# A change to a kernel

A Trainium2 kernel in raw Bass. Each change is traced through the code before it is run; then its result is given, and at the end why.

## The inputs

From the reference program:

~~~python
kernel_name = 'mk_adaln_d1_jaxref_r8_f7d8bc'
~~~

The reference program's inputs, by name, type and shape:

~~~text
L0_attn_x: float32 [16, 512, 128]
L0_attn_Win: float32 [128, 256]
L0_attn_bin_: float32 [256]
L0_attn_Bp: float32 [256, 16]
L0_attn_Cp: float32 [16, 256]
L0_attn_Dp: float32 [256]
L0_attn_Wout: float32 [256, 128]
L0_attn_bout: float32 [128]
L0_ffn_Wr: float32 [128, 8]
L0_ffn_br: float32 [8]
L0_ffn_W1: float32 [8, 128, 512]
L0_ffn_b1: float32 [8, 512]
L0_ffn_g1: float32 [8, 512]
L0_ffn_be1: float32 [8, 512]
L0_ffn_W2: float32 [8, 512, 128]
L0_ffn_b2: float32 [8, 128]
L0_ffn_g2: float32 [8, 128]
L0_ffn_be2: float32 [8, 128]
L0_c: float32 [16, 128]
L0_wmod: float32 [128, 768]
~~~

## The kernel

This version passes the check below. Parts that the changes do not touch are left out, as marked.

~~~python
from contextlib import ExitStack
import concourse.bass as bass
from concourse import mybir
def adaln_ssm_moe_kernel(nc, x_in, win_in, bin_in, bp_in, cp_in, dp_in, wout_in, bout_in, wr_in, br_in,
                         w1_in, b1_in, g1_in, be1_in, w2_in, b2_in, g2_in, be2_in, c_in, wmod_in, out):
    F32, F32R, BF16 = mybir.dt.float32, mybir.dt.float32r, mybir.dt.bfloat16
    I32, U32 = mybir.dt.int32, mybir.dt.uint32
    ALU = mybir.AluOpType
    ACT = mybir.ActivationFunctionType
    AX = mybir.AxisListType.X
    B, L, D = x_in.shape
    P = 128
    J = L // P
    T = B * L
    NT = T // P
    DI, NS = bp_in.shape
    CI = DI // P
    E, _, F = w1_in.shape
    CF = F // P
    TOPK = 2
    EPS = 1e-5
    DECAY = 0.9
    REGION = T + P
    EXPERT_TILES = TOPK * NT + E - 1
    SPARE = E * REGION
    NSPARE = EXPERT_TILES - TOPK * NT
    TAGS = 2
    ROW = TAGS + D
    TOKEN, EXPERT, H = slice(0, 1), slice(1, 2), slice(TAGS, TAGS + D)
    LOGITS = slice(TAGS + D, TAGS + D + E)
    NOWHERE = 65536.0
    ROUND1_BATCHES = 4
    GROUP_ENDS = (ROUND1_BATCHES, 7, 10, 13, 14, 15, 16)
# ... lines 34 to 39 left out
    rows_d = nc.dram_tensor("expert_rows", (SPARE + NSPARE * P, ROW), F32, kind="Internal").ap()
    results_d = nc.dram_tensor("expert_results", (TOPK * T, D), F32, kind="Internal").ap()
    results_v = results_d.rearrange("(n p k) d -> p n (k d)", p=P, k=TOPK)
    sums_d = nc.dram_tensor("column_sums", (2, E, D), F32, kind="Internal").ap()
    shifts_d = nc.dram_tensor("expert_shifts", (E, 3 * D), F32, kind="Internal").ap()
    gates_d = nc.dram_tensor("gate_b_rows", (1, B * D), F32, kind="Internal").ap()
    with ExitStack() as ctx:
        def sb(name, shape, dt=F32):
            return ctx.enter_context(nc.sbuf_tensor(name, shape, dt))
        def sem(name):
            return ctx.enter_context(nc.semaphore(name))
        bank = [ctx.enter_context(nc.psum_tensor(f"bank{n}", [P, 512], F32)) for n in range(8)]
        X = sb("X", [P, NT, D])
# ... lines 53 to 55 left out
        SLOTS = 8
# ... lines 57 to 73 left out
        RESULTS = 8
# ... lines 75 to 96 left out
        WIDE = P + E
        ident_wr = sb("ident_wr", [P, WIDE])
        ident, wr = ident_wr[:, 0:P], ident_wr[:, P:WIDE]
        before = sb("before", [P, P], BF16)
# ... lines 101 to 107 left out
        token_i = sb("token_i", [P, NT], I32)
        token = sb("token", [P, NT])
        padding = sb("padding", [P, ROW])
        lead = sb("lead", [P, NT])
# ... lines 112 to 131 left out
        RING = 6
        rows_ring = sb("rows_ring", [P, RING, J, TAGS + WIDE])
        rows = [rows_ring[:, k, :, :] for k in range(RING)]
        last_rows = rows_ring[:, RING - 1, :, :].rearrange("p j r -> p (j r)")
        cp = last_rows[0:NS, 0:DI]
        g1r, be1r = [last_rows[0:E * CF, DI + n * P:DI + (n + 1) * P] for n in range(2)]
        offs = rows_ring[:, RING - 2, 0, 0:P].bitcast(I32)
        logit = [sb(f"logit_{q}", [P, J, E]) for q in range(2)]
        best = sb("best", [P, NT, 8])
        besti = [sb(f"besti_{q}", [P, J, 8], U32) for q in range(2)]
        hot = [sb(f"hot_{q}", [P, J, TOPK, E]) for q in range(2)]
        hots = [sb(f"hots_{q}", [P, J + 1, E], BF16) for q in range(2)]
        region = sb("region", [P, E], BF16)
        placed = [sb(f"placed_{q}", [P, J, TOPK, E]) for q in range(2)]
        slot = [sb(f"slot_{k}", [P, J, TOPK], I32) for k in range(RING)]
        GROUPS = len(GROUP_ENDS)
        EE = GROUPS * E
# ... lines 149 to 171 left out
        DEPTH = 3
# ... lines 173 to 184 left out
        VS = 8
        vs = [wmod[:, (2 + n) * D:(3 + n) * D] for n in range(4)] + [win[:, n * D:(n + 1) * D] for n in range(2)] + [sb(f"vs_{n}", [P, D])[:] for n in range(6, VS)]
        second_gains = [t[0:E, :] for t in vs[VS - 2:]]
        TARGETS = 32
        target = [sb(f"target_{n}", [P, 1], I32) for n in range(TARGETS)]
        gate = sb("gate", [P, TOPK, NT])
        ACC = slice(WIDE, WIDE + J * E)
        COUNTS = slice(WIDE + J * E, WIDE + J * E + E)
        TABLE = WIDE + J * E + E
# ... lines 194 to 198 left out
        EARLY_TURN = 6
        EARLY = EXPERT_TILES // 8 + 1 - EARLY_TURN
        FIRST_COMBINED, LAST_PIECE = 53, EXPERT_TILES + 1
        GB_PARTS = 4
        LAST = B - 1
        HALF = J // 2
        LAST_SHIFTED = EXPERT_TILES - 5
        EARLY_H = 2
        def tiles_for(b):
            return GROUP_ENDS[[b < end for end in GROUP_ENDS].index(True)] * J * TOPK + E - 1
        def piece_tile(b, j):
            return FIRST_COMBINED + (b * J + j) * (LAST_PIECE - FIRST_COMBINED) // (EARLY * J - 1)
        def pieces_at(i):
            return [(b, j) for b in range(EARLY) for j in range(J) if piece_tile(b, j) == i]
        assert all(tiles_for(b) + 14 <= piece_tile(b, 0) for b in range(EARLY))
        WIDE_UNTIL = 32
# ... lines 215 to 220 left out
        def ring(i):
            return i % (2 * SLOTS) if i < WIDE_UNTIL else i % SLOTS
        def result_count(i):
            return 16 * (i // RESULTS + 1)
        def shift_lane(i):
            return ring(i) // 2 if i < WIDE_UNTIL else ring(i)
        def shift_uses(i):
            until = i // 2 * 2 + 2 if i < WIDE_UNTIL else i + 1
            return sum(shift_lane(m) == shift_lane(i) for m in range(until))
        def last_user(i):
            return max((m for m in range(i) if ring(m) == ring(i)), default=None)
# ... lines 232 to 241 left out
        TURNED = EARLY - 1
# ... lines 243 to 247 left out
        XL = B // 2
# ... lines 249 to 262 left out
        (n1_ready, t1_done, h1T_ready, xi0_done, xi1_done, xi0_ready, xi1_ready, z_done,
         scan_ready, mix_ready, mix_done) = [sem(n) for n in (
             "n1_ready", "t1_done", "h1T_ready", "xi0_done", "xi1_done", "xi0_ready", "xi1_ready", "z_done",
             "scan_ready", "mix_ready", "mix_done")]
        (x1_ready, n2_ready, t2_done, h2T_ready, back_done, rows_ready, logit_ready, best_ready,
         besti_ready, hot_ready, hots_ready, carry_ready, rank_done, placed_ready, slot_ready,
         ids_ready) = [sem(n) for n in (
             "x1_ready", "n2_ready", "t2_done", "h2T_ready", "back_done", "rows_ready", "logit_ready",
             "best_ready", "besti_ready", "hot_ready", "hots_ready", "carry_ready", "rank_done",
             "placed_ready", "slot_ready", "ids_ready")]
        mv_ready, ve_ready, guess_ready, nm_ready = [sem(n) for n in ("mv_ready", "ve_ready", "guess_ready", "nm_ready")]
        newton = [[sem(f"{what}{n}_ready") for what in ("sq", "hv", "rs")] for n in range(2)]
        cube_ready = sem("cube_ready")
        stats_ready, first_stats_ready, first_mv_ready = sem("stats_ready"), sem("first_stats_ready"), sem("first_mv_ready")
        ROW_LANES = 6
        rows_stored = [sem(f"row_group_stored{m}") for m in range(ROW_LANES)]
        sums_done, sums_copied, sums_stored, sums_loaded, w2_ready = (
            sem("sums_done"), sem("sums_copied"), sem("sums_stored"), sem("sums_loaded"), sem("w2_ready"))
# ... lines 281 to 301 left out
        def on(i, n):
            return not isinstance(i, int) or 0 <= i < n
        FIRST1, LAST1 = -2, B + 2
        SUMS_FROM, W2_FROM, W2_PIECES = 2, 12, 5
        SPLIT_FROM = 3
# ... lines 307 to 311 left out
        TURN = 8
        FIRST2, LAST2 = 0, EXPERT_TILES + 6
        assert E == B // 2
        def row_groups(batches, m):
            return 16 * len(range(m, batches * J * TOPK, ROW_LANES))
        def norms(s):
            return slice(0 if on(s - 3, EXPERT_TILES) else 1, 2 if on(s - 6, EXPERT_TILES) else 1)
        def run(step, first):
            for s in range(first, LAST1 + 1):
                step(s, s % 2, s // 2, s % RING)
        def run_tiles(step):
            for s in range(FIRST2, LAST2 + 1):
                step(s, s % TURN)
        def wide(ap):
            return ap.rearrange("p (o d) -> p o d", o=1)
        def tiles(b):
            return bass.ds(b * J, J)
        @block.sync
        def _(sp):
            sp.dma_start(c_sb[:], c_in).then_inc(c_loaded, 16)
            NX = NT // XL
# ... lines 333 to 347 left out
            def load_x(n):
                sp.dma_start(X[:, n * NX:(n + 1) * NX, :], x_v[:, n * NX:(n + 1) * NX, :]).then_inc(x_loaded[n], 16)
            def load_w1(n):
                sp.dma_start(w1_raw[:, n * W1E:(n + 1) * W1E, :], w1_in[n * W1E:(n + 1) * W1E].rearrange("e p f -> p e f")).then_inc(w1_loaded, 16)
# ... lines 352 to 386 left out
            AT_ONCE = 4
            row_of, expert_of = {}, {}
            def load_row_numbers(i):
                ids = range(i, min(i + AT_ONCE, EXPERT_TILES))
                _, values = nc.values_load_multi_w_load_instructions(
                    tile_row[0:1, i:ids[-1] + 1], engines=(mybir.EngineType.SP,), min_val=0, max_val=SPARE + (NSPARE - 1) * P,
                    skip_runtime_bounds_check_because="cut off at the first and the last row where the table is written")
                row_of.update(zip(ids, values))
            def load_expert_numbers(i):
                ids = range(i, min(i + AT_ONCE, EXPERT_TILES))
                _, values = nc.values_load_multi_w_load_instructions(
                    experts[0:1, i:ids[-1] + 1], engines=(mybir.EngineType.SP,), min_val=0, max_val=E - 1,
                    skip_runtime_bounds_check_because="a count of experts, cut off at E - 1")
                expert_of.update(zip(ids, values))
            for n in range(0, SLOTS, AT_ONCE):
                load_row_numbers(n)
            def rows_of_batches(count):
                for m in range(ROW_LANES):
                    sp.wait_ge(rows_stored[m], row_groups(count, m))
            rows_of_batches(ROUND1_BATCHES)
            def load_rows(i, n):
                sp.dma_start(hrow[n], rows_d[bass.ds(row_of[i], P), :]).then_inc(hrow_loaded[n], 16)
            SHIFT_LAG = SLOTS - 2
            def load_shifts(i):
                if i % AT_ONCE == 0:
                    load_expert_numbers(i)
                if i == SLOTS:
                    sp.wait_ge(b1_stored, 32)
                if last_user(i) is not None:
                    sp.wait_ge(y_ready, last_user(i) + 1)
                sp.dma_start(shift_rows[ring(i)], shifts_d[bass.ds(expert_of[i], 1), :].broadcast_to([P, 3 * D])).then_inc(shifts_loaded[shift_lane(i)], 16)
            def load_next(i):
                if i % AT_ONCE == 0:
                    load_row_numbers(i)
                sp.wait_ge(t3_done, i + 1 - SLOTS)
                sp.wait_ge(target_ready, i + 1 - SLOTS)
                load_rows(i, i % SLOTS)
                load_shifts(i - SHIFT_LAG)
# ... lines 425 to 429 left out
            def store_padding(e):
                if e == 0:
                    sp.wait_ge(counts_ready, 1)
                if e % AT_ONCE == 0:
                    _, values = nc.values_load_multi_w_load_instructions(
                        cnt_i[0:1, GROUPS - 1, e:e + AT_ONCE], engines=(mybir.EngineType.SP,), min_val=0, max_val=T)
                    count_of.update(zip(range(e, e + AT_ONCE), values))
                sp.dma_start(rows_d[bass.ds(count_of[e] + e * REGION, P), :], padding[:]).then_inc(padding_stored, 16)
            PADDED_AT = ROUND1 - E
# ... lines 439 to 442 left out
            FIRST_BATCHES = GROUP_ENDS[2]
            LAST_ROWS = FIRST_BATCHES * J * TOPK - E + 1
            sp.wait_ge(table_ready, 2)
            rows_of_batches(FIRST_BATCHES)
            def results_of(tiles_stored):
                for i in range(tiles_stored - RESULTS, tiles_stored):
                    sp.wait_ge(results_stored[i % RESULTS], result_count(i))
            def load_early(b):
                if b == 0 or tiles_for(b) > tiles_for(b - 1):
                    results_of(tiles_for(b))
                if b >= 2:
                    sp.wait_ge(early_sum_ready, (b - 1) * J)
                sp.dma_start(early01[b % 2], results_v[:, tiles(b), :]).then_inc(early_loaded[b % 2], 16)
            def store_early(b):
                sp.wait_ge(early_out_ready, (b + 1) * J)
                sp.dma_start(out_v[:, tiles(b), :], X[:, tiles(b), :]).then_inc(out_stored, 16)
            def load_gb(n):
                part = slice(n * B // GB_PARTS, (n + 1) * B // GB_PARTS)
                if n == 0:
                    sp.wait_ge(gb_stored, 16)
                    sp.wait_ge(w2_ready, W2_STEPS)
                sp.dma_start(gb_rows[:, part, :], gates_d.rearrange("o (b d) -> o b d", b=B)[:, part, :].broadcast_to(
                    [P, B // GB_PARTS, D])).then_inc(gb_loaded, 16)
            GB_AT = {ROUND1 + 6 + 2 * n: n for n in range(GB_PARTS)}
            STORED_AT = {piece_tile(b, 0) + 23: b for b in range(EARLY - 2)}
            LOADED_AT = {piece_tile(b, 0) + 1: b for b in range(EARLY)}
# ... lines 469 to 474 left out
                if i in GB_AT:
                    load_gb(GB_AT[i])
                if i in LOADED_AT:
                    load_early(LOADED_AT[i])
                if i in STORED_AT:
                    store_early(STORED_AT[i])
            for b in range(EARLY - 2):
                if piece_tile(b, 0) + 23 >= EXPERT_TILES:
                    store_early(b)
            def load_late(b):
                results_of(tiles_for(b))
                sp.dma_start(late01[b], results_v[:, tiles(b), :]).then_inc(late_loaded[b], 16)
            sp.wait_ge(early_sum_ready, (EARLY - 1) * J)
            load_late(11)
            for n in range(EXPERT_TILES - SHIFT_LAG, EXPERT_TILES):
                load_shifts(n)
            load_late(12)
            load_late(13)
            load_late(14)
            store_early(EARLY - 2)
            results_of(EXPERT_TILES)
            sp.wait_ge(y_done, EXPERT_TILES)
            sp.dma_start(late01[LAST][:, 0:HALF, :], results_v[:, LAST * J:LAST * J + HALF, :]).then_inc(late_loaded[LAST], 16)
            sp.dma_start(late01[LAST][:, HALF:J, :], results_v[:, LAST * J + HALF:B * J, :]).then_inc(last_half_loaded, 16)
            def store_late(b):
                sp.wait_ge(late_out_ready, b - TURNED + 1)
                sp.dma_start(out_v[:, tiles(b), :], X[:, tiles(b), :]).then_inc(out_stored, 16)
            def store_last(h):
                sp.wait_ge(last_out_ready, h + 1)
                half = slice(LAST * J + h * HALF, LAST * J + (h + 1) * HALF)
                sp.dma_start(out_v[:, half, :], X[:, half, :]).then_inc(out_stored, 16)
            for b in range(TURNED, LAST - 2):
                store_late(b)
            store_last(0)
            for b in range(LAST - 2, LAST):
                store_late(b)
            store_last(1)
            sp.wait_ge(out_stored, 16 * (B + 1))
        @block.gpsimd
        def _(pool):
            nc.gpsimd.iota(offs[:], pattern=[[1, P]], base=0, channel_multiplier=-1).then_inc(pool_consts, 1)
            nc.gpsimd.iota(iota_ei[:], pattern=[[1, E]], base=0, channel_multiplier=0).then_inc(pool_consts, 1)
            nc.gpsimd.iota(token_i[:], pattern=[[TOPK * P, NT]], base=0, channel_multiplier=TOPK).then_inc(pool_consts, 1)
            nc.gpsimd.memset(decay[:], DECAY).then_inc(pool_consts, 1)
            nc.gpsimd.memset(ones[:], 1.0).then_inc(pool_consts, 1)
            pool.wait_ge(dve_setup, SETUP_PADDING)
            nc.gpsimd.memset(b2_rows, 0.0).then_inc(b2_zeroed, 1)
            def rows_of(b):
                pool.wait_ge(rows_ready, b + 1)
                pool.wait_ge(ids_ready, b + 1)
                pool.wait_ge(slot_ready, b + 1)
                pool.nop(nofuse=True)
            def store_rows(q, n, g):
                if g >= ROW_LANES:
                    pool.wait_ge(rows_stored[g % ROW_LANES], 16 * (g // ROW_LANES))
                    pool.nop(nofuse=True)
                nc.gpsimd.indirect_dma_start(
                    out=rows_d, out_offset=bass.IndirectOffsetOnAxis(ap=slot[q][:, n // TOPK, n % TOPK:n % TOPK + 1], axis=0),
                    in_=rows[q][:, n // TOPK, 0:ROW], in_offset=None).then_inc(rows_stored[g % ROW_LANES], 16)
            sent = [0]
            def store_next(count):
                for n in range(sent[0], sent[0] + count):
                    store_rows(n // (J * TOPK) % RING, n % (J * TOPK), n)
                sent[0] += count
            def add_shift(i):
                k = ring(i)
                pool.wait_ge(vs_ready, i + 1)
                if last_user(i) is not None:
                    pool.wait_ge(results_stored[last_user(i) % RESULTS], result_count(last_user(i)))
                nc.gpsimd.tensor_tensor(wide(y[k]), wide(vs[i % VS]), wide(shift_rows[k][:, 2 * D:3 * D]), ALU.add).then_inc(y_ready, 1)
            def store_results(i):
                k = ring(i)
                pool.wait_ge(target_ready, i + 1)
                if i >= RESULTS:
                    pool.wait_ge(results_stored[i % RESULTS], result_count(i - RESULTS))
                if i >= LAST_SHIFTED:
                    pool.wait_ge(last_y_ready, i + 1 - LAST_SHIFTED)
                else:
                    pool.wait_ge(y_ready, i + 1)
                pool.nop(nofuse=True)
                nc.gpsimd.indirect_dma_start(
                    out=results_d, out_offset=bass.IndirectOffsetOnAxis(ap=target[i % TARGETS][:], axis=0),
                    in_=y[k], in_offset=None, bounds_check=TOPK * T - 1, oob_is_err=False,
                ).then_inc(results_stored[i % RESULTS], 16)
            FILLING = 7
            for b in range(B):
                rows_of(b)
                store_next(1)
                if b + 1 == B:
                    store_next(1)
                    break
                pool.wait_ge(scan_ready, min(b + 4, B))
                pool.nop(nofuse=True)
                store_next(1)
                pool.wait_ge(logit_ready, b + 2)
                pool.nop(nofuse=True)
                store_next(1)
                pool.wait_ge(besti_ready, b + 2)
                pool.nop(nofuse=True)
                store_next(1)
                pool.wait_ge(ids_ready, b + 2)
                pool.nop(nofuse=True)
                store_next(1)
                pool.wait_ge(mv_ready, min(b + 4, B))
                pool.nop(nofuse=True)
                store_next(1)
            for i in range(FILLING):
                pool.wait_ge(r_ready, i + 2)
                pool.nop(nofuse=True)
                store_next(1)
                pool.wait_ge(stf_ready, i + 1)
                pool.nop(nofuse=True)
                store_next(1)
            def early_gb_of(b, j):
                pool.wait_ge(early_sum_ready, b * J + j + 1)
                if b == 0 and j == 0:
                    pool.wait_ge(gb_loaded, 16 * GB_PARTS)
                if b >= 2:
                    pool.wait_ge(early_out_ready, (b - 2) * J + j + 1)
                nc.gpsimd.tensor_tensor(early_gb[b % 2][:, j:j + 1, :], ysum[b % 2][:, j:j + 1, :], gb_rows[:, b:b + 1, :],
                                        ALU.mult).then_inc(early_gb_ready, 1)
            def early_out_of(b, j):
                x_part = X[:, b * J + j:b * J + j + 1, :]
                pool.wait_ge(early_gb_ready, b * J + j + 1)
                nc.gpsimd.tensor_tensor(x_part, x_part, early_gb[b % 2][:, j:j + 1, :], ALU.add).then_inc(early_out_ready, 1)
            for i in range(LAST_SHIFTED):
                for b, j in pieces_at(i + 2):
                    if b < EARLY - 1:
                        early_gb_of(b, j)
                for b, j in pieces_at(i + 1):
                    if b < EARLY - 1:
                        early_out_of(b, j)
                add_shift(i)
                if i > 0:
                    store_results(i - 1)
                if i % 2 == 1 and sent[0] < B * J * TOPK:
                    store_next(1)
            assert sent[0] == B * J * TOPK
            for i in range(LAST_SHIFTED - 1, EXPERT_TILES):
                store_results(i)
        @block.scalar
        def _(act):
            act.wait_ge(c_loaded, 16)
            nc.scalar.activation(c_act[:], c_sb[:], ACT.Silu).then_inc(act_setup, 1)
            act.wait_ge(dve_setup, SETUP_PADDING)
            for e in range(E):
                ins = nc.scalar.activation(b1_parts[:, e, :], padding[:, TAGS:TAGS + 1].broadcast_to([P, F]), ACT.Copy)
            ins.then_inc(act_setup, 1)
            def split_b1():
                act.wait_ge(gains_loaded, 80)
                act.wait_ge(dve_setup, SETUP_PADDING)
                nc.scalar.activation(b1hi, b1f[:], ACT.Copy).then_inc(act_setup, 1)
                nc.scalar.activation(onesr[:], onesf[:], ACT.Copy).then_inc(act_setup, 1)
            def normalise(b, dst, x_tiles, rs_, nm_, pieces):
                for j in pieces:
                    ins = nc.scalar.activation(dst[:, j:j + 1, :], X[:, bass.ds(b * J + j, 1), :], ACT.Identity,
                                               bias=nm_[:, x_tiles + j:x_tiles + j + 1],
                                               scale=rs_[:, x_tiles + j:x_tiles + j + 1])
                return ins
            def high_part(i, of):
                act.wait_ge(t3_done, i + 1)
                nc.scalar.activation(h3hi[i % DEPTH], of, ACT.Copy).then_inc(h3hi_ready, 1)
            def hidden(i):
                act.wait_ge(h_done, i + 1)
                nc.scalar.activation(r[i % DEPTH], bank[1 + i % 2][:], ACT.Relu).then_inc(r_ready, 1)
            def hidden_turned(i):
                act.wait_ge(tr_done, i + 1)
                nc.scalar.activation(rT[i % DEPTH], bank[3 * (1 - i % 2)][:], ACT.Copy).then_inc(rT_ready, 1)
            def mixer_step(s, q, e, k):
# ... lines 644 to 677 left out
                if on(s - 2, B):
                    act.wait_ge(back_done, s - 1)
                    k2 = (k - 2) % RING
                    if on(s - 2 - RING, B):
                        for m in range(ROW_LANES):
                            act.wait_ge(rows_stored[m], row_groups(s - 1 - RING, m))
                    nc.scalar.activation(rows[k2][:, 0:J - 1, TAGS:], back, ACT.Copy)
                    nc.scalar.activation(rows[k2][:, J - 1:J, TAGS:], back_last, ACT.Copy).then_inc(rows_ready, 1)
                if on(s, B):
                    act.wait_ge(scan_ready, s + 1)
# ... lines 688 to 696 left out
            def half_gates():
                act.wait_ge(lead_ready, 1)
                nc.scalar.activation(gate[:, 0, :], lead[:], ACT.Tanh, scale=0.5).then_inc(half_gate_ready, 1)
                nc.scalar.activation(root_of_eps[:], eps[:], ACT.Sqrt)
            def early_y0g(b, j):
                if b == 0 and j == 0:
                    act.wait_ge(gates_ready, 1)
                if j == 0:
                    act.wait_ge(early_loaded[b % 2], b // 2 * 16 + 16)
                    if b >= 2:
                        act.wait_ge(early_sum_ready, (b - 1) * J)
                nc.scalar.activation(y0g[b % 2][:, j, :], early01[b % 2][:, j, 0:D], ACT.Copy,
                                     scale=gate[:, 0, b * J + j:b * J + j + 1]).then_inc(early_y0g_ready, 1)
            def late_y0g(b, groups):
                if groups[0] == 0:
                    act.wait_ge(late_loaded[b], 16)
                for j in groups:
                    nc.scalar.activation(late01[b][:, j, 0:D], late01[b][:, j, 0:D], ACT.Copy,
                                         scale=gate[:, 0, b * J + j:b * J + j + 1]).then_inc(early_y0g_ready, 1)
# ... lines 716 to 749 left out
            def write_late(b):
                act.wait_ge(late_total_done, b - TURNED + 1)
                nc.scalar.activation(X[:, tiles(b), :], late_total[b], ACT.Copy).then_inc(late_out_ready, 1)
            def late_y1g(b):
                for j in range(J):
                    ins = nc.scalar.activation(late01[b][:, j, D:2 * D], late01[b][:, j, D:2 * D], ACT.Copy,
                                               scale=gate[:, 1, b * J + j:b * J + j + 1])
                ins.then_inc(late_y1g_ready, 1)
# ... lines 758 to 769 left out
        def _(dve):
            vec = nc.vector
            done = [0]
            def mark(ins):
                ins.then_inc(dve_setup, 1)
                done[0] += 1
# ... lines 776 to 779 left out
            vec.tensor_scalar(base_e[:], iota_ei[:], float(REGION), None, ALU.mult)
            vec.tensor_copy(token[:], token_i[:])
            vec.tensor_scalar(own_tile[:], offs[:, 0:1], -1.0, None, ALU.mult)
            vec.memset(begin_row[:, EE:EE + 1], float(SPARE))
# ... lines 784 to 815 left out
            def gains_setup():
                dve.wait_ge(pe_setup, 4)
                vec.tensor_copy(g1T[:], bank[7][:, 0:E * CF])
                vec.tensor_scalar(be1_g1m[:, :, 1], bank[7][:, 0:E * CF], 1.0 / F, None, ALU.mult)
                mark(vec.tensor_copy(be1_g1m[:, :, 0], bank[7][:, E * CF:2 * E * CF]))
                assert done[0] == SETUP_SUMS
                dve.wait_ge(act_setup, 3)
                mark(vec.tensor_tensor(b1lo[:], b1f[:], b1hi, ALU.subtract))
                assert done[0] == SETUP_END
            ticks = [0]
            def after_table_steps():
                dve.wait_ge(table_step, ticks[0])
            def table_step_done(ins):
                ins.then_inc(table_step, 1)
                ticks[0] += 1
            def ends_of(parts):
                table_step_done(vec.tensor_tensor_scan(ends[:, 0:parts], onesf[:, 0:parts], nt_f[:, 0:parts], 0.0, ALU.mult, ALU.add))
            def passed(parts):
                vec.tensor_scalar(past[:, 0:parts], ends[:, 0:parts], own_tile[:], None, ALU.is_le)
                table_step_done(vec.scalar_tensor_tensor(hop[:, 0:parts], ends[:, 0:parts], own_tile[:], jump[:, 0:parts], ALU.is_le, ALU.mult))
            def own_sums(parts):
                vec.tensor_reduce(own_e[:], past[:, 0:parts], axis=AX, op=ALU.add)
                table_step_done(vec.tensor_reduce(own_hop[:], hop[:, 0:parts], axis=AX, op=ALU.add))
            def own_first_row():
                table_step_done(vec.scalar_tensor_tensor(own_row[:], own_tile[:], float(P), own_hop[:], ALU.mult, ALU.add))
            def spread_out():
                vec.tensor_scalar(spread[:, 0, :], ident[:], own_e[:], None, ALU.mult)
                ins = vec.tensor_scalar(spread[:, 1, :], ident[:], own_row[:], None, ALU.mult)
                ins.then_inc(spread_ready, 1)
            def round1_table(s, m):
                n = (s - TABLE1_FROM) * 5 + m
                if not 0 <= n < 10:
                    return
                if n == 0:
                    dve.wait_ge(placed_ready, ROUND1_BATCHES + 1)
                else:
                    after_table_steps()
                if n == 0:
                    table_step_done(vec.tensor_scalar(nt_i[:, 0:E], cnt_i[:, 0, :], P.bit_length() - 1, None, ALU.logical_shift_right))
                if n == 1:
                    table_step_done(vec.tensor_copy(nt_f[:, 0:E], nt_i[:, 0:E]))
                if n == 2:
                    vec.tensor_copy(full[:, E:2 * E], nt_f[:, 0:E])
                    table_step_done(vec.tensor_scalar(jump[:, 0:E], nt_f[:, 0:E], -float(P), float(REGION), ALU.mult, ALU.add))
                if n == 3:
                    ends_of(E)
                if n == 4:
                    passed(E)
                if n == 5:
                    own_sums(E)
                if n == 6:
                    own_first_row()
                if n == 7:
                    spread_out()
                if n == 8:
                    table_step_done(vec.scalar_tensor_tensor(hop[:, 0:E], full[:, E:2 * E], float(ROUND1), ends[:, 0:E], ALU.add, ALU.subtract))
                if n == 9:
                    table_step_done(vec.scalar_tensor_tensor(full[:, 0:E], hop[:, 0:E], 0.0, full[:, E:2 * E], ALU.max, ALU.min))
            def round2_table(n):
                if n == 0:
# ... lines 876 to 911 left out
            def write_table(of, begin, end):
                tile_of, row_of = of[:, TABLE:TABLE + end - begin], of[:, TABLE + P:TABLE + P + end - begin]
                vec.tensor_copy(tile_e[:, begin:end], tile_of)
                vec.tensor_scalar(experts[:, begin:end], tile_of, float(E - 1), None, ALU.min)
                vec.tensor_scalar(tile_row[:, begin:end], row_of, 0.0, float(SPARE + (NSPARE - 1) * P), ALU.max, ALU.min).then_inc(table_ready, 1)
            def first_stats(b, j):
                if j == 0:
                    dve.wait_ge(x_loaded[b * XL // B] if b else first_x_loaded, 16)
                ins = vec.bn_stats(st[b % 2][:, J + j, :], X[:, b * J + j:b * J + j + 1, :])
                if j == J - 1:
                    ins.then_inc(first_stats_ready, 1)
            def first_mv(b):
                dve.wait_ge(first_stats_ready, b + 1)
                dve.nop(nofuse=True)
                for j in range(J, 2 * J):
                    ins = vec.bn_aggr(mv[b % 2][:, j, :], st[b % 2][:, j, :])
                ins.then_inc(first_mv_ready, 1)
            def first_norm(b):
                for j in range(J):
                    first_stats(b, j)
                first_mv(b)
            def table_link(ins):
                table_step_done(ins)
                after_table_steps()
# ... lines 936 to 948 left out
            def scale_w2(s, m):
                n = (s - W2_FROM) * W2_PIECES + m
                if 0 <= n < E * CF:
                    if n == 0:
                        dve.wait_ge(sums_loaded, 16)
                    ins = vec.scalar_tensor_tensor(W2[:, n:n + 1, :], W2[:, n:n + 1, :], g1T[:, n:n + 1],
                                                   means[:, n // CF:n // CF + 1, :], ALU.mult, ALU.subtract)
                    if m == W2_PIECES - 1 or n == E * CF - 1:
                        ins.then_inc(w2_ready, 1)
            def copy_sums(half):
                part = slice(half * E // 2, (half + 1) * E // 2)
                dve.wait_ge(sums_done, half + 1)
                dve.wait_ge(b2_loaded, 16)
                vec.tensor_tensor(w2_sums[:, part, :], bank[4][0:2, :].rearrange("k (e d) -> k e d", d=D),
                                  b2_rows[:, part, :], ALU.add).then_inc(sums_copied, 1)
            def low_part(i, of):
                dve.wait_ge(h3hi_ready, i + 1)
                vec.tensor_tensor(h3lo[i % DEPTH], of, h3hi[i % DEPTH], ALU.subtract).then_inc(h3lo_ready, 1)
            def hidden_stats(i):
                dve.wait_ge(r_ready, i + 1)
                dve.nop(nofuse=True)
                vec.bn_stats(stf[i % 2][:], r[i % DEPTH]).then_inc(stf_ready, 1)
            def mixer_step(s, q, e, k):
                if s == B + 1:
                    for i in range(EARLY_H):
                        low_part(i, first_rows[i])
                if s == B + 2:
                    hidden_stats(0)
                p = 1 - q
                both = slice(0 if on(s - 1, B) else J, 2 * J if on(s + 2, B) else J)
                a, b, c = s - 1, s + 2, s - 3
                following = on(s + 3, B) and s >= 1
                root = s + 1 if s >= 1 else 1
                k3 = (k - 3) % RING
                any_norm = on(a, B) or on(b, B)
                if on(a, B):
                    dve.wait_ge(z_done, s)
                    vec.tensor_tensor_scan(scan[p][:], decay[:], bank[3][:], 0.0, ALU.mult, ALU.add).then_inc(scan_ready, 1)
                if s == 1:
                    dve.wait_ge(first_mv_ready, 3)
                    root_of(2)
                    first_norm(3)
                    gains_setup()
                if on(s - SPLIT_FROM - 1, E):
                    part = slice(s - SPLIT_FROM - 1, s - SPLIT_FROM)
                    dve.wait_ge(w1hi_ready, s - SPLIT_FROM)
                    vec.tensor_tensor(W1lo[:, part, :], w1_raw[:, part, :], W1hi[:, part, :], ALU.subtract).then_inc(w1lo_ready, 1)
                if s == SUMS_FROM + E // 2:
                    copy_sums(0)
                if s == SUMS_FROM + E:
                    copy_sums(1)
                if on(c, B):
                    dve.wait_ge(rows_ready, c + 1)
                    vec.tensor_tensor(logit[p][:], rows[k3][:, :, LOGITS],
                                      br[:].rearrange("p (o e) -> p o e", o=1).broadcast_to([P, J, E]),
                                      ALU.add).then_inc(logit_ready, 1)
                scale_w2(s, 0)
                round1_table(s, 0)
                if on(c, B):
                    dve.wait_ge(logit_ready, c + 1)
                    dve.nop(nofuse=True)
                    for j in range(J):
                        ins = vec.max(best[:, c * J + j, :], logit[p][:, j, :])
                    ins.then_inc(best_ready, 1)
                scale_w2(s, 1)
                round1_table(s, 1)
                if on(c, B):
                    dve.wait_ge(best_ready, c + 1)
                    dve.nop(nofuse=True)
                    for j in range(J):
                        ins = vec.max_index(besti[p][:, j, :], best[:, c * J + j, :], logit[p][:, j, :])
                    ins.then_inc(besti_ready, 1)
                if following:
                    first_stats(s + 3, 0)
                if on(c, B):
                    dve.wait_ge(besti_ready, c + 1)
                    vec.tensor_tensor(
                        hot[p][:], iota_e[:].rearrange("p (a b e) -> p a b e", a=1, b=1).broadcast_to([P, J, TOPK, E]),
                        besti[p][:, :, 0:TOPK].rearrange("p j (k o) -> p j k o", o=1).broadcast_to([P, J, TOPK, E]),
                        ALU.is_equal).then_inc(hot_ready, 1)
                    vec.tensor_copy(rows[k3][:, :, 0], token[:, tiles(c)])
                    dve.wait_ge(hot_ready, c + 1)
                    vec.tensor_tensor(hots[p][:, 0:J, :], hot[p][:, :, 0, :], hot[p][:, :, 1, :], ALU.add).then_inc(hots_ready, 1)
                if on(a, B):
                    xa = X[:, tiles(a), :]
                    dve.wait_ge(mix_done, s)
                    vec.tensor_tensor(xa, xa, bank[5][:].rearrange("p (j d) -> p j d", j=J), ALU.add).then_inc(x1_ready, 1)
                if on(c, B):
                    vec.tensor_copy(rows[k3][:, :, 1], besti[p][:, :, 0]).then_inc(ids_ready, 1)
                if on(a, B):
                    dve.wait_ge(x1_ready, s)
                    dve.nop(nofuse=True)
                    for j in range(J):
                        ins = vec.bn_stats(st[q][:, j, :], X[:, bass.ds(a * J + j, 1), :])
                    ins.then_inc(stats_ready, 1)
                if following:
                    first_stats(s + 3, 1)
                if on(a, B):
                    dve.wait_ge(stats_ready, s)
                    dve.nop(nofuse=True)
                    for j in range(J):
                        ins = vec.bn_aggr(mv[q][:, j, :], st[q][:, j, :])
                    ins.then_inc(mv_ready, 1)
                scale_w2(s, 2)
                round1_table(s, 2)
                def square(n):
                    if any_norm:
                        dve.wait_ge(newton[0][2] if n else guess_ready, root)
                        vec.tensor_tensor(sq[q][:, both], rs[q][:, both], rs[q][:, both], ALU.mult).then_inc(newton[n][0], 1)
                def times_v(n):
                    if any_norm:
                        dve.wait_ge(newton[n][0], root)
                        vec.scalar_tensor_tensor(hv[q][:, both], sq[q][:, both], -0.5 * 0.375 ** 3 if n else 1.0, ve[q][:, both],
                                                 ALU.mult, ALU.mult).then_inc(newton[n][1], 1)
                def cube():
                    if any_norm:
                        dve.wait_ge(newton[0][1], root)
                        vec.scalar_tensor_tensor(sq[q][:, both], hv[q][:, both], 10.0 / 3.0, hv[q][:, both], ALU.subtract,
                                                 ALU.mult).then_inc(cube_ready, 1)
                def refine(n):
                    if any_norm:
                        if n:
                            dve.wait_ge(newton[1][1], root)
                        else:
                            dve.wait_ge(cube_ready, root)
                        vec.scalar_tensor_tensor(rs[q][:, both], hv[q][:, both] if n else sq[q][:, both], 1.5 * 0.375 if n else 5.0,
                                                 rs[q][:, both], ALU.add, ALU.mult).then_inc(newton[n][2], 1)
                if any_norm:
                    if on(a, B):
                        dve.wait_ge(mv_ready, s)
                    if on(b, B):
                        dve.wait_ge(first_mv_ready, b + 1)
                    vec.tensor_scalar(ve[q][:, both], mv[q][:, both, 1], EPS, None, ALU.add).then_inc(ve_ready, 1)
                if following:
                    first_stats(s + 3, 2)
                if any_norm:
                    dve.wait_ge(ve_ready, root)
                    if on(s, B):
                        dve.wait_ge(n1_ready, s + 1)
                    if on(s - 3, B):
                        dve.wait_ge(n2_ready, s - 2)
                    vec.tensor_scalar(rs[q][:, both].bitcast(I32), ve[q][:, both].bitcast(I32), -0.5, float(0x5F3759DF),
                                      ALU.mult, ALU.add).then_inc(guess_ready, 1)
                if following:
                    first_stats(s + 3, 3)
                square(0)
                scale_w2(s, 3)
                round1_table(s, 3)
# ... lines 1097 to 1115 left out
                if on(c, B):
                    dve.wait_ge(placed_ready, c + 1)
                    with nc.allow_low_precision(reason="one whole number below 2**24 and zeros"):
                        vec.tensor_reduce(slot[k3][:], placed[p][:], axis=AX, op=ALU.add).then_inc(slot_ready, 1)
                times_v(1)
                scale_w2(s, 4)
# ... lines 1122 to 1127 left out
            first_norm(0)
            mixer_step(FIRST1, 0, FIRST1 // 2, FIRST1 % RING)
            for j in range(J):
                first_stats(1, j)
# ... lines 1132 to 1156 left out
            def target_of(i, n):
                dve.wait_ge(hrow_loaded[n], (i + SLOTS - n) * (16 // SLOTS))
                if i >= TARGETS:
                    dve.wait_ge(results_stored[(i - TARGETS) % RESULTS], result_count(i - TARGETS))
                vec.tensor_scalar(target[i % TARGETS][:], hrow[n][:, EXPERT], tile_e[:, i:i + 1],
                                  hrow[n][:, TOKEN], ALU.not_equal, ALU.add).then_inc(target_ready, 1)
            def last_y(i, p):
                k = ring(i)
                dve.wait_ge(vg_ready, i + 1)
                dve.wait_ge(rse_ready, i + 4)
                dve.wait_ge(results_stored[last_user(i) % RESULTS], result_count(last_user(i)))
                vec.scalar_tensor_tensor(wide(y[k]), wide(vg[p][:]), rse[p][:, 1:2], wide(shift_rows[k][:, 2 * D:3 * D]),
                                         ALU.mult, ALU.add).then_inc(last_y_ready, 1)
            def values(s, q, p):
                k5 = ring(s - 5)
                dve.wait_ge(y_done, s - 4)
                dve.wait_ge(shifts_loaded[shift_lane(s - 5)], 16 * shift_uses(s - 5))
                dve.wait_ge(rse_ready, s - 4)
                vec.scalar_tensor_tensor(wide(v0[p]), wide(bank[4 + p][:, 0:D]), rse[q][:, 0:1],
                                         wide(shift_rows[k5][:, 0:D]), ALU.mult, ALU.add).then_inc(v0_ready, 1)
            def reciprocals(s, p):
                both = norms(s - 1)
                dve.wait_ge(sde_ready, s - 3)
                if on(s - 9, LAST_SHIFTED):
                    dve.wait_ge(vs_ready, s - 8)
                vec.reciprocal(rse[p][:, both], sde[p][:, both]).then_inc(rse_ready, 1)
            def scaled(s, p):
                vec.scalar_tensor_tensor(wide(vg[p][:]), wide(v[p][:]), mve[p][:, 1, 0:1], wide(shift_rows[ring(s - 7)][:, D:2 * D]),
                                         ALU.subtract, ALU.mult).then_inc(vg_ready, 1)
                if s - 7 >= LAST_SHIFTED:
                    last_y(s - 7, p)
            def value_stats(s, q):
                dve.wait_ge(v_ready, s - 5)
                dve.nop(nofuse=True)
                vec.bn_stats(sty[q][:], v[q][:]).then_inc(sty_ready, 1)
            def value_norm(s, q):
                dve.wait_ge(sty_ready, s - 5)
                dve.nop(nofuse=True)
                return vec.bn_aggr(mve[q][:, 1, :], sty[q][:])
            def hidden_norm(s, q, p):
                dve.wait_ge(stf_ready, s - 2)
                dve.nop(nofuse=True)
                return vec.bn_aggr(mve[q][:, 0, :], stf[p][:])
            def last_step(s, n):
# ... lines 1201 to 1248 left out
            def all_gates():
                dve.wait_ge(half_gate_ready, 1)
                vec.tensor_scalar(gate[:, 1, :], gate[:, 0, :], -0.5, 0.5, ALU.mult, ALU.add)
                vec.tensor_scalar(gate[:, 0, :], gate[:, 0, :], 0.5, 0.5, ALU.mult, ALU.add).then_inc(gates_ready, 1)
            def early_sum(b, j):
                dve.wait_ge(early_y0g_ready, b * J + j + 1)
                if b >= 2 and j == 0:
                    dve.wait_ge(early_gb_ready, (b - 1) * J)
                ins = vec.scalar_tensor_tensor(ysum[b % 2][:, j, :], early01[b % 2][:, j, D:2 * D],
                                               gate[:, 1, b * J + j:b * J + j + 1], y0g[b % 2][:, j, :], ALU.mult, ALU.add)
                ins.then_inc(early_sum_ready, 1)
            def late_sum(b, groups):
                for j in groups:
                    dve.wait_ge(early_y0g_ready, b * J + j + 1)
                    ins = vec.scalar_tensor_tensor(late_sums[b][:, j, :], late01[b][:, j, D:2 * D],
                                                   gate[:, 1, b * J + j:b * J + j + 1], late01[b][:, j, 0:D], ALU.mult, ALU.add)
                    if b < LAST:
                        ins.then_inc(early_sum_ready, 1)
                if b == LAST:
                    ins.then_inc(last_sum_ready, 1)
# ... lines 1269 to 1273 left out
            for b in range(TURNED, LAST):
                of = late_products[b]
                if b in sums_in_banks:
                    of = sums_in_banks[b]
                    dve.wait_ge(late_sum_done, b - min(sums_in_banks) + 1)
                else:
                    if b >= EARLY:
# ... lines 1281 to 1294 left out
        def _(pe):
# ... lines 1296 to 1299 left out
            def keep_busy(times, to=6):
                for _ in range(times):
                    mm(bank[to][:, 0:P], ident[:], ident[:], start=True, stop=True)
# ... lines 1303 to 1313 left out
            def gains():
                pe.wait_ge(gains_loaded, 80)
                tr(bank[7][:, 0:E * CF], g1r[:], ident[0:E * CF, 0:E * CF])
                tr(bank[7][:, E * CF:2 * E * CF], be1r[:], ident[0:E * CF, 0:E * CF]).then_inc(pe_setup, 1)
            def sums_of(e):
                if e == 0:
                    pe.wait_ge(dve_setup, SETUP_SUMS)
                    pe.wait_ge(w2_loaded, 16)
                if e == E // 2:
                    pe.wait_ge(sums_copied, 1)
                for ch in range(CF):
                    ins = mm(bank[4][0:2, e * D % 512:e * D % 512 + D], be1_g1m[:, e * CF + ch, :],
                             W2[:, e * CF + ch, :], start=(ch == 0), stop=(ch == CF - 1))
                if e % (E // 2) == E // 2 - 1:
                    ins.then_inc(sums_done, 1)
            def transpose_batch(to, of):
                for j in range(J):
                    ins = tr(bank[to][:, j * P:(j + 1) * P], of(j), ident[:])
                return ins
            expert_of = {}
            def load_expert(i):
                _, values = nc.values_load_multi_w_load_instructions(
                    experts[0:1, i:i + 1], engines=(mybir.EngineType.PE,), min_val=0, max_val=E - 1,
                    skip_runtime_bounds_check_because="a count of experts, cut off at E - 1")
                expert_of[i] = values[0]
            def turn_rows(i, to):
                row_slot = i % SLOTS
                pe.wait_ge(hrow_loaded[row_slot], (i + SLOTS - row_slot) * (16 // SLOTS))
                tr(to, hrow[row_slot][:, H], ident[:]).then_inc(t3_done, 1)
            def hidden(i):
                e, q = expert_of[i], i % 2
                h = bank[1 + q][:].rearrange("p (o f) -> p o f", o=1)
                pe.wait_ge(h3lo_ready, i + 1)
                if i >= 2:
                    pe.wait_ge(r_ready, i - 1)
                mm(h, onesr[:], b1_parts[:, bass.ds(e, 1), :], start=True, stop=False)
                mm(h, h3hi[i % DEPTH], W1hi[:, bass.ds(e, 1), :], start=False, stop=False)
                mm(h, h3hi[i % DEPTH], W1lo[:, bass.ds(e, 1), :], start=False, stop=False)
                mm(h, h3lo[i % DEPTH], W1hi[:, bass.ds(e, 1), :], start=False, stop=True).then_inc(h_done, 1)
            def turn_hidden(i):
                pe.wait_ge(r_ready, i + 1)
                for ch in range(CF):
                    ins = tr(bank[3 * (1 - i % 2)][:, ch * P:(ch + 1) * P], r[i % DEPTH][:, ch * P:(ch + 1) * P], ident[:])
                ins.then_inc(tr_done, 1)
# ... lines 1358 to 1429 left out
            pe.wait_ge(carry_ready, B)
            pe.wait_ge(x1_ready, B)
            mm(bank[5][:, 0:E], ones[:], hots[B % 2][:, J, :], start=True, stop=True).then_inc(count_done, 1)
            pe.wait_ge(placed_ready, B)
# ... lines 1434 to 1463 left out
            for b in range(TURNED, LAST):
                mm(late_total[b], ident[:], X[:, tiles(b), :], start=True, stop=False)
            pe.wait_ge(v0_ready, EXPERT_TILES)
            keep_busy(24, to=5)
            def sum_of_halves(b, half):
                if half == 0:
                    pe.wait_ge(early_y0g_ready, (b + 1) * J)
                else:
                    pe.wait_ge(late_y1g_ready, b - min(sums_in_banks) + 1)
                ins = mm(sums_in_banks[b], ident[:], late01[b][:, :, half * D:(half + 1) * D], start=(half == 0), stop=(half == 1))
                if half == 1:
                    ins.then_inc(late_sum_done, 1)
            def total_of(b):
                pe.wait_ge(late_gb_ready, b - TURNED + 1)
                mm(late_total[b], ident[:], late_products[b], start=False, stop=True).then_inc(late_total_done, 1)
# ... lines 1479 to 1486 left out
SETUP_PADDING, SETUP_CT, SETUP_MOD, SETUP_GB, SETUP_MIX, SETUP_SUMS, SETUP_END = 2, 3, 4, 8, 12, 13, 14
_INS = ['L0_attn_x', 'L0_attn_Win', 'L0_attn_bin_', 'L0_attn_Bp', 'L0_attn_Cp', 'L0_attn_Dp', 'L0_attn_Wout',
        'L0_attn_bout', 'L0_ffn_Wr', 'L0_ffn_br', 'L0_ffn_W1', 'L0_ffn_b1', 'L0_ffn_g1', 'L0_ffn_be1', 'L0_ffn_W2',
        'L0_ffn_b2', 'L0_ffn_g2', 'L0_ffn_be2', 'L0_c', 'L0_wmod']
def kernel(**inputs):
# ... lines 1492 to 1496 left out
    for name in _INS:
        a = _np.ascontiguousarray(inputs[name])
        arrays[f"in_{name}"] = a
        args.append(nc.dram_tensor(f"in_{name}", a.shape, mybir.dt.from_np(a.dtype), kind="ExternalInput").ap())
    shape = tuple(inputs['L0_attn_x'].shape)
    args.append(nc.dram_tensor("out_x", shape, mybir.dt.float32, kind="ExternalOutput").ap())
# ... lines 1503 to 1506 left out
~~~

## The check

Each version is built for the chip and then run in the instruction-level simulator with its race detector on. The run must end, and the outputs must be finite and agree with the reference within bounds. A version can fail by a data race, a semaphore race, a deadlock, NaN or inf, wrong values, a read of memory that it has not written, or a refusal by the build. The simulator fills memory that was never written with NaN and refuses most reads of bytes that still belong to an earlier tile.

## Change 1, to the kernel above

~~~diff
--- before.py
+++ after.py
@@ -531,6 +531,14 @@
                 nc.gpsimd.indirect_dma_start(
                     out=rows_d, out_offset=bass.IndirectOffsetOnAxis(ap=slot[q][:, n // TOPK, n % TOPK:n % TOPK + 1], axis=0),
                     in_=rows[q][:, n // TOPK, 0:ROW], in_offset=None).then_inc(rows_stored[g % ROW_LANES], 16)
+            def tags_of(b):
+                pool.wait_ge(besti_ready, b + 1)
+                if b >= RING:
+                    for m in range(ROW_LANES):
+                        pool.wait_ge(rows_stored[m], row_groups(b + 1 - RING, m))
+                pool.nop(nofuse=True)
+                nc.gpsimd.tensor_copy(rows[b % RING][:, :, 0], token[:, tiles(b)])
+                nc.gpsimd.tensor_copy(rows[b % RING][:, :, 1], besti[b % 2][:, :, 0]).then_inc(ids_ready, 1)
             sent = [0]
             def store_next(count):
                 for n in range(sent[0], sent[0] + count):
@@ -557,6 +565,7 @@
                     in_=y[k], in_offset=None, bounds_check=TOPK * T - 1, oob_is_err=False,
                 ).then_inc(results_stored[i % RESULTS], 16)
             FILLING = 7
+            tags_of(0)
             for b in range(B):
                 rows_of(b)
                 store_next(1)
@@ -569,10 +578,9 @@
                 pool.wait_ge(logit_ready, b + 2)
                 pool.nop(nofuse=True)
                 store_next(1)
-                pool.wait_ge(besti_ready, b + 2)
-                pool.nop(nofuse=True)
+                tags_of(b + 1)
                 store_next(1)
-                pool.wait_ge(ids_ready, b + 2)
+                pool.wait_ge(x1_ready, min(b + 4, B))
                 pool.nop(nofuse=True)
                 store_next(1)
                 pool.wait_ge(mv_ready, min(b + 4, B))
@@ -1014,6 +1022,8 @@
                 round1_table(s, 1)
                 if on(c, B):
                     dve.wait_ge(best_ready, c + 1)
+                    if on(c - 2, B):
+                        dve.wait_ge(ids_ready, c - 1)
                     dve.nop(nofuse=True)
                     for j in range(J):
                         ins = vec.max_index(besti[p][:, j, :], best[:, c * J + j, :], logit[p][:, j, :])
@@ -1026,15 +1036,12 @@
                         hot[p][:], iota_e[:].rearrange("p (a b e) -> p a b e", a=1, b=1).broadcast_to([P, J, TOPK, E]),
                         besti[p][:, :, 0:TOPK].rearrange("p j (k o) -> p j k o", o=1).broadcast_to([P, J, TOPK, E]),
                         ALU.is_equal).then_inc(hot_ready, 1)
-                    vec.tensor_copy(rows[k3][:, :, 0], token[:, tiles(c)])
                     dve.wait_ge(hot_ready, c + 1)
                     vec.tensor_tensor(hots[p][:, 0:J, :], hot[p][:, :, 0, :], hot[p][:, :, 1, :], ALU.add).then_inc(hots_ready, 1)
                 if on(a, B):
                     xa = X[:, tiles(a), :]
                     dve.wait_ge(mix_done, s)
                     vec.tensor_tensor(xa, xa, bank[5][:].rearrange("p (j d) -> p j d", j=J), ALU.add).then_inc(x1_ready, 1)
-                if on(c, B):
-                    vec.tensor_copy(rows[k3][:, :, 1], besti[p][:, :, 0]).then_inc(ids_ready, 1)
                 if on(a, B):
                     dve.wait_ge(x1_ready, s)
                     dve.nop(nofuse=True)
~~~

### Trace

1. The diff in order.
- Hunk 1 adds `tags_of(b)` on GpSimd. It waits on `besti_ready` and on the six `rows_stored` lanes, then copies `token` and `besti[b % 2]` into columns 0 and 1 of `rows[b % RING]` and increments `ids_ready`.
- Hunk 2 calls `tags_of(0)` before the batch loop.
- Hunk 3 turns the `besti_ready, b + 2` wait into `tags_of(b + 1)`, and the `ids_ready, b + 2` wait into `x1_ready, min(b + 4, B)`.
- Hunk 4 adds `dve.wait_ge(ids_ready, c - 1)` before `vec.max_index`.
- Hunk 5 removes both DVE tag copies, one of which carried the `ids_ready` increment.

2. Sizes. The late loads name batches 11 to 14 and `LAST = B - 1`, and `GROUP_ENDS` ends at 16, so B = 16 and E = 8. `first_stats(s + 3, 3)` is the last piece, so J = 4. A batch has J * TOPK = 8 stores. RING = 6 and ROW_LANES = 6. No allocation changes.

3. Are slot and parity the same as before? DVE has c = s - 3, `p = 1 - q` and q = s % 2. For c = 0: s = 3, q = 1, p = 0. For c = 7: s = 10, q = 0, p = 1. For c = 15: s = 18, p = 1. So p = c % 2, matching `besti[b % 2]`. Likewise `k3 = (k - 3) % RING` equals c % 6, matching `rows[b % RING]`. Both copies have shape [P, J] on each side: `token[:, tiles(b)]` is J wide, and `besti[b % 2][:, :, 0]` is J wide.

4. Are the operands legal on GpSimd? `rows_ring`, `token` and `besti` are all SBUF tensors. The U32 to F32 copy has small expert numbers, exact in fp32. The step in `rows` is TAGS + WIDE = 2 + 136 = 138 elements along the same partition, with partitions in dim 0. No PSUM is touched. `tiles` and `row_groups` are defined before the block functions.

5. Who writes the new sources first? `token` comes from `vec.tensor_copy(token[:], token_i[:])` in DVE setup. The first Pool read follows `pool.wait_ge(besti_ready, 1)`, whose increment comes from a DVE instruction far later in DVE's strict FIFO, behind many semaphore waits. `besti[0]` is written by the J `max_index` instructions, and the last one increments. Both reads are covered.

6. Is the destination free? Slot 5 also holds `cp`, `g1r` and `be1r`, and slot 4 holds `offs`. The former DVE writes came after `dve.wait_ge(rows_ready, c + 1)`. That wait also precedes logit, best and `besti_ready`, so the Pool write carries the same history: ScalarE has already written columns from TAGS on for that batch. For batch 5, `gains_setup()` was at s = 1, while `besti_ready` reaches 6 at s = 8. DVE's read of `LOGITS` in the slot has also completed, since best waits on `logit_ready`. ScalarE's columns start at TAGS = 2, disjoint from 0 and 1.

7. Slot reuse. For b = 6 each lane must reach `row_groups(1, m)`, covering stores 0 to 7, exactly batch 0, the former user of slot 0. For b = 15 it is `row_groups(10, m)`, stores 0 to 79, through batch 9 in slot 3; 15 % 6 = 3. Each store on a lane first waits for its predecessor, `16 * (g // ROW_LANES)`, so counts are not filled by mixed DMAs.

8. Can Pool wait for stores it has not issued? Each full loop trip calls `store_next(1)` six times: after rows_of, scan, logit, tags, x1 and mv. At `tags_of(b + 1)`, 6b + 3 stores are issued.
- b = 5: 33 issued, 8 needed.
- b = 10: 63 issued, 48 needed.
- b = 14: 87 issued, 80 needed.
At b = 15 the loop breaks earlier. The needed stores are always issued.

9. Does hunk 4 close a cycle with DVE? At batch c, DVE (step s = c + 3) needs `tags_of(c - 2)`, in Pool trip b = c - 3. Pool's waits before it include:
- `slot_ready` and `ids_ready` c - 2, with the slot written in DVE step c;
- `scan_ready` min(c + 1, 16), met at step c + 1;
- `logit_ready` c - 1 and `besti_ready` c - 1, met in step c + 1;
- the previous trip's `x1_ready` and `mv_ready` min(c, 16), met in step c.
All precede step c + 3. First trip: c = 2 waits for 1, which is `tags_of(0)`, requiring only `besti_ready` 1 from s = 3. Middle: c = 8 at s = 11 needs 7, `tags_of(6)` in trip 5, whose scan wait is 9. Last: c = 15 at s = 18 needs 14, `tags_of(13)` in trip 12, whose scan wait is 16, reached at s = 16. No cycle among printed lines.

10. Is `besti` protected against overwrite? `max_index` for c writes the buffer of c - 2. `dve.wait_ge(ids_ready, c - 1)` means tags 0 to c - 2 are done. DVE's own read of it by `hot` was finished at `hot_ready`, waited on in step c + 1. Covered on both engines.

11. Does the increment on only the second copy cover the first? The Trainium skill's GPSIMD Engine Reference says the Q7 cores do not synchronise between consecutive Pool instructions, but core k serves the same 16 partitions of each and takes N + 1 only after finishing its share of N. Completion of the second on all cores therefore covers the first. The copies write different columns and do not read each other.

12. Do the DMAs see the tags? `rows_of(b)` keeps `pool.wait_ge(ids_ready, b + 1)` before the first possible store of batch b. Trip b sends store numbers 6b to 6b + 5, all in batches up to b: at b = 3, stores 18 to 23 are batch 2. At b = 15, stores 90 and 91 are batch 11. Batch 15 is sent after trip 15's `ids_ready` 16. Calls run over `tags_of(0)` and 1 to 15, giving 16 increments.

13. Removed waits. The Pool `ids_ready, b + 2` wait guarded nothing read in that trip; `rows_of(b + 1)` repeats it. `x1_ready` gets one increment per batch from DVE, so min(b + 4, 16) is reachable: 4 at s = 4, 16 at s = 16. At b = 0 that needs DVE step 4, where c = 1 skips the new wait. DVE's `hot_ready` and `x1_ready` waits remain after the removed copies. `ids_ready` now has a single incrementer, Pool, so no mixed increments.

14. Left out: DVE's rank and placement lines. If they wait on `ids_ready`, they are unseen; nothing printed shows it. The same holds for the unprinted ScalarE and PE lines.

15. Weighing: no fault emerges. The riskiest new access is Pool's read of `besti[b % 2]` against the later `max_index`, closed by `dve.wait_ge(ids_ready, c - 1)`. The next is the tag write into a reused slot, closed by the six lane waits with enough stores issued. The forecast is that the version passes.

Verdict before the run: it passes the check (chance of passing: 89 in 100).

### Result

The version passed the check. It also gave the right result on a Trainium2 chip.

## Why change 1 passed

A near version read memory that it had not written, or went out of bounds:

~~~text
RuntimeError: Attempt to read data for sbuf tensor besti_1 (id: 98) accessed memory that's uninitialized
~~~

From that version to this one:

~~~diff
--- before.py
+++ after.py
@@ -539,5 +539,5 @@
                 pool.nop(nofuse=True)
                 nc.gpsimd.tensor_copy(rows[b % RING][:, :, 0], token[:, tiles(b)])
-                nc.gpsimd.tensor_copy(rows[b % RING][:, :, 1], besti[(b + 1) % 2][:, :, 0]).then_inc(ids_ready, 1)
+                nc.gpsimd.tensor_copy(rows[b % RING][:, :, 1], besti[b % 2][:, :, 0]).then_inc(ids_ready, 1)
             sent = [0]
             def store_next(count):
~~~

`tags_of(b)` reads `besti[b % 2]` on GpSimd while DVE fills the two buffers in turn, so parity and order must both hold.

DVE handles batch c at step c + 3 with `p = 1 - q`, which equals c % 2. `max_index` therefore writes `besti_0` for batch 0 and `besti_1` for batch 1. `tags_of(0)` runs after `pool.wait_ge(besti_ready, b + 1)`, that is, after the value 1, when only `besti_0` is guaranteed. The near version read `besti[(b + 1) % 2]`, so its first call read `besti_1` with nothing ordering that read after batch 1's write. The message names exactly that tensor as uninitialized. In this version `besti[b % 2][:, :, 0]` names the buffer whose write the wait covers.

The other direction is an overwrite: batch c reuses the buffer of c - 2. `dve.wait_ge(ids_ready, c - 1)` holds `max_index` until tags 0 to c - 2 are copied. Removing that wait was not run.

A reused rows slot is freed by the six `rows_stored` waits with `row_groups(b + 1 - RING, m)`. At `tags_of(15)` they need the first 80 stores, and Pool has issued 87 by then, so it does not wait for a store it has yet to issue. These rules come from the code. The pass on Trainium2 is a separate result from the simulator's.

The trace in hindsight. The forecast was right. Steps 3 and 5 decided it: parity c % 2 on both engines, and `besti[0]` written before `besti_ready` reaches 1, the very point where the near version failed. Steps 8 to 10 closed slot reuse, the wait cycle and the overwrite; recounts give 33 against 8, 63 against 48 and 87 against 80 stores, as written. Step 14 rested on left-out lines: an unseen wait on `ids_ready` could have closed a cycle. The finished run shows that no such wait deadlocks this version, though it does not show what those lines contain.

To carry over. When a copy from a double-buffered tensor moves to another engine, check on the first trip that its index names the buffer its wait covers, and that the writer waits for the moved read before reusing that buffer.
